# First full version of a hand-synchronised two-layer kernel: gated recurrence, top-2 mixture of experts, causal attention and a per-sequence expert FFN

A Trainium2 kernel in raw Bass, reviewed for correctness before it was run.

## The reference

~~~python
import numpy as np
import jax
import jax.numpy as jnp
def _softmax(x, axis=-1):
    return jax.nn.softmax(x, axis=axis)
def _gelu(x):
    return jax.nn.gelu(x, approximate=True)
def _silu(x):
    return jax.nn.silu(x)
def _sigmoid(x):
    return jax.nn.sigmoid(x)
def _layernorm(x, axis=-1, eps=1e-05):
    m = jnp.mean(x, axis=axis, keepdims=True)
    v = jnp.var(x, axis=axis, keepdims=True)
    return (x - m) / jnp.sqrt(v + eps)
def _scatter_add(tgt, idx, src, axis=0):
    return tgt.at[idx].add(src)
def _segment_sum(src, seg, n):
    return jax.ops.segment_sum(src, seg, n)
kernel_name = 'mk_seq_preln_d2_jaxref_r8_2ea513'
def setup_inputs(seed: int=0):
    np.random.seed(seed)
    _w = jnp.asarray
    def _L0_attn_setup():
        import jax, jax.numpy as jnp
        import numpy as np
        D_MODEL = 128
        B, S = (4, 512)
        def _linear_scan(x_scan, a):
            def combine(l, r):
                al, xl = l
                ar, xr = r
                return (al * ar, ar * xl + xr)
            _, h = jax.lax.associative_scan(combine, (a, x_scan), axis=1)
            return h
        key = jax.random.key(seed)
        ks = jax.random.split(key, 4)
        scale = 1.0 / np.sqrt(D_MODEL)
        return {'x': jax.random.normal(ks[0], (B, S, D_MODEL), dtype=jnp.float32), 'Wg': jax.random.normal(ks[1], (D_MODEL, D_MODEL), dtype=jnp.float32) * scale, 'bg': jnp.zeros((D_MODEL,), dtype=jnp.float32), 'Wv': jax.random.normal(ks[2], (D_MODEL, D_MODEL), dtype=jnp.float32) * scale, 'bv': jnp.zeros((D_MODEL,), dtype=jnp.float32), 'Wd': jax.random.normal(ks[3], (D_MODEL, D_MODEL), dtype=jnp.float32) * scale, 'bd': jnp.ones((D_MODEL,), dtype=jnp.float32)}
    _L0_attn_in = _L0_attn_setup()
    def _L0_ffn_setup():
        import jax, jax.numpy as jnp
        import numpy as np
        DIM = 128
        HIDDEN = 256
        N_EXPERTS = 8
        TOP_K = 2
        EPS = 1e-06
        def rms_norm(x, scale, eps=EPS):
            ms = jnp.mean(jnp.square(x.astype(jnp.float32)), axis=-1, keepdims=True)
            s = scale.astype(jnp.float32) * jax.lax.rsqrt(ms + eps)
            return x * s.astype(x.dtype)
        def moe_linear(xf, ids, W):
            E = W.shape[0]
            out = jnp.zeros((xf.shape[0], W.shape[1]), dtype=xf.dtype)
            for e in range(E):
                out = out + jnp.where((ids == e)[:, None], xf @ W[e].T, 0.0)
            return out
        key = jax.random.key(seed)
        k1, k2, k3, k4 = jax.random.split(key, 4)
        x = jax.random.normal(k1, (4, 512, DIM), dtype=jnp.float32)
        norm_scale = jnp.ones((DIM,), dtype=jnp.float32)
        w_router = jax.random.normal(k2, (N_EXPERTS, DIM), dtype=jnp.float32) / np.sqrt(DIM)
        lim_up = np.sqrt(6.0 / (DIM + 2 * HIDDEN))
        w_up = jax.random.uniform(k3, (N_EXPERTS, 2 * HIDDEN, DIM), dtype=jnp.float32, minval=-lim_up, maxval=lim_up)
        lim_dn = np.sqrt(6.0 / (HIDDEN + DIM))
        w_down = jax.random.uniform(k4, (N_EXPERTS, DIM, HIDDEN), dtype=jnp.float32, minval=-lim_dn, maxval=lim_dn)
        return {'x': x, 'norm_scale': norm_scale, 'w_router': w_router, 'w_up': w_up, 'w_down': w_down}
    _L0_ffn_in = _L0_ffn_setup()
    def _L1_attn_setup():
        import jax, jax.numpy as jnp
        import numpy as np
        H = 8
        D = 64
        E = 128
        def sinusoidal_pe(T, d, dtype=jnp.float32):
            pos = jnp.arange(T, dtype=jnp.float32)[:, None]
            div = jnp.exp(jnp.arange(0, d, 2, dtype=jnp.float32) * (-np.log(10000.0) / d))
            ang = pos * div
            pe = jnp.stack([jnp.sin(ang), jnp.cos(ang)], axis=-1).reshape(T, d)
            return pe.astype(dtype)
        key = jax.random.key(seed)
        k1, k2, k3 = jax.random.split(key, 3)
        B, T = (2, 256)
        x = jax.random.normal(k1, (B, T, E), dtype=jnp.float32)
        Wqkv = jax.random.normal(k2, (3 * H * D, E), dtype=jnp.float32) * (1.0 / np.sqrt(E))
        Wo = jax.random.normal(k3, (E, H * D), dtype=jnp.float32) * (1.0 / np.sqrt(H * D))
        return {'x': x, 'Wqkv': Wqkv, 'Wo': Wo}
    _L1_attn_in = _L1_attn_setup()
    def _L1_ffn_setup():
        import jax, jax.numpy as jnp
        import numpy as np
        D_MODEL = 128
        D_FF = 512
        NUM_EXPERTS = 8
        B, N = (16, 128)
        key = jax.random.key(seed)
        ks = jax.random.split(key, 7)
        s_in = 1.0 / np.sqrt(D_MODEL)
        s_ff = 1.0 / np.sqrt(D_FF)
        return {'x': jax.random.normal(ks[0], (B, N, D_MODEL), dtype=jnp.float32), 'Wr': jax.random.uniform(ks[1], (D_MODEL, NUM_EXPERTS), jnp.float32, -s_in, s_in), 'br': jax.random.uniform(ks[2], (NUM_EXPERTS,), jnp.float32, -s_in, s_in), 'W1': jax.random.uniform(ks[3], (NUM_EXPERTS, D_MODEL, D_FF), jnp.float32, -s_in, s_in), 'b1': jax.random.uniform(ks[4], (NUM_EXPERTS, D_FF), jnp.float32, -s_in, s_in), 'W2': jax.random.uniform(ks[5], (NUM_EXPERTS, D_FF, D_MODEL), jnp.float32, -s_ff, s_ff), 'b2': jax.random.uniform(ks[6], (NUM_EXPERTS, D_MODEL), jnp.float32, -s_ff, s_ff)}
    _L1_ffn_in = _L1_ffn_setup()
    _d = {'L0_attn_x': _L0_attn_in['x'], 'L0_attn_Wg': _L0_attn_in['Wg'], 'L0_attn_bg': _L0_attn_in['bg'], 'L0_attn_Wv': _L0_attn_in['Wv'], 'L0_attn_bv': _L0_attn_in['bv'], 'L0_attn_Wd': _L0_attn_in['Wd'], 'L0_attn_bd': _L0_attn_in['bd'], 'L0_ffn_norm_scale': _L0_ffn_in['norm_scale'], 'L0_ffn_w_router': _L0_ffn_in['w_router'], 'L0_ffn_w_up': _L0_ffn_in['w_up'], 'L0_ffn_w_down': _L0_ffn_in['w_down'], 'L1_attn_Wqkv': _L1_attn_in['Wqkv'], 'L1_attn_Wo': _L1_attn_in['Wo'], 'L1_ffn_Wr': _L1_ffn_in['Wr'], 'L1_ffn_br': _L1_ffn_in['br'], 'L1_ffn_W1': _L1_ffn_in['W1'], 'L1_ffn_b1': _L1_ffn_in['b1'], 'L1_ffn_W2': _L1_ffn_in['W2'], 'L1_ffn_b2': _L1_ffn_in['b2']}
    _x0 = _d['L0_attn_x']
    _d['L0_attn_x'] = jax.random.normal(jax.random.fold_in(jax.random.key(seed), 1), (2, 1024, 128), dtype=_x0.dtype)
    del _x0
    return _d
def reference(L0_attn_x, L0_attn_Wg, L0_attn_bg, L0_attn_Wv, L0_attn_bv, L0_attn_Wd, L0_attn_bd, L0_ffn_norm_scale, L0_ffn_w_router, L0_ffn_w_up, L0_ffn_w_down, L1_attn_Wqkv, L1_attn_Wo, L1_ffn_Wr, L1_ffn_br, L1_ffn_W1, L1_ffn_b1, L1_ffn_W2, L1_ffn_b2):
    def _L0_attn_ref(x, Wg, bg, Wv, bv, Wd, bd):
        import jax, jax.numpy as jnp
        import numpy as np
        D_MODEL = 128
        B, S = (4, 512)
        def _linear_scan(x_scan, a):
            def combine(l, r):
                al, xl = l
                ar, xr = r
                return (al * ar, ar * xl + xr)
            _, h = jax.lax.associative_scan(combine, (a, x_scan), axis=1)
            return h
        g = jnp.einsum('bsd,de->bse', x, Wg) + bg
        v = jnp.einsum('bsd,de->bse', x, Wv) + bv
        d = jnp.einsum('bsd,de->bse', x, Wd) + bd
        x_scan = jax.nn.sigmoid(g) * jnp.tanh(v)
        a = 0.001 + 0.998 * jax.nn.sigmoid(d)
        return _linear_scan(x_scan, a)
    def _L0_ffn_ref(x, norm_scale, w_router, w_up, w_down):
        import jax, jax.numpy as jnp
        import numpy as np
        DIM = 128
        HIDDEN = 256
        N_EXPERTS = 8
        TOP_K = 2
        EPS = 1e-06
        def rms_norm(x, scale, eps=EPS):
            ms = jnp.mean(jnp.square(x.astype(jnp.float32)), axis=-1, keepdims=True)
            s = scale.astype(jnp.float32) * jax.lax.rsqrt(ms + eps)
            return x * s.astype(x.dtype)
        def moe_linear(xf, ids, W):
            E = W.shape[0]
            out = jnp.zeros((xf.shape[0], W.shape[1]), dtype=xf.dtype)
            for e in range(E):
                out = out + jnp.where((ids == e)[:, None], xf @ W[e].T, 0.0)
            return out
        B, S, D = x.shape
        skip = x
        xn = rms_norm(x, norm_scale)
        scores = (xn @ w_router.T).astype(jnp.float32)
        scores_topk, idx = jax.lax.top_k(scores, TOP_K)
        weights = jax.nn.softmax(scores_topk, axis=-1)
        xf = jnp.broadcast_to(xn[..., None, :], (B, S, TOP_K, D)).reshape(-1, D)
        ids = idx.reshape(-1)
        up = moe_linear(xf, ids, w_up)
        u, gate = jnp.split(up, 2, axis=-1)
        h = u * jax.nn.silu(gate)
        down = moe_linear(h, ids, w_down)
        down = down.reshape(B, S, TOP_K, D)
        out = jnp.sum(down * weights[..., None].astype(down.dtype), axis=-2)
        return out + skip
    def _L1_attn_ref(x, Wqkv, Wo):
        import jax, jax.numpy as jnp
        import numpy as np
        H = 8
        D = 64
        E = 128
        def sinusoidal_pe(T, d, dtype=jnp.float32):
            pos = jnp.arange(T, dtype=jnp.float32)[:, None]
            div = jnp.exp(jnp.arange(0, d, 2, dtype=jnp.float32) * (-np.log(10000.0) / d))
            ang = pos * div
            pe = jnp.stack([jnp.sin(ang), jnp.cos(ang)], axis=-1).reshape(T, d)
            return pe.astype(dtype)
        B, T, _ = x.shape
        qkv = jnp.einsum('bte,fe->btf', x, Wqkv)
        qkv = qkv.reshape(B, T, H, 3 * D)
        q, k, v = jnp.split(qkv, 3, axis=-1)
        q = q.transpose(0, 2, 1, 3)
        k = k.transpose(0, 2, 1, 3)
        v = v.transpose(0, 2, 1, 3)
        pe = sinusoidal_pe(T, D, q.dtype)
        q = q + pe[None, None]
        k = k + pe[None, None]
        causal = jnp.tril(jnp.ones((T, T), dtype=bool))
        scores = jnp.einsum('bhtd,bhsd->bhts', q, k) / jnp.sqrt(jnp.asarray(D, q.dtype))
        scores = jnp.where(causal[None, None], scores, jnp.asarray(-jnp.inf, q.dtype))
        probs = jax.nn.softmax(scores, axis=-1)
        attn = jnp.einsum('bhts,bhsd->bhtd', probs, v)
        out = attn.transpose(0, 2, 1, 3).reshape(B, T, H * D)
        out = jnp.einsum('btf,ef->bte', out, Wo)
        return out
    def _L1_ffn_ref(x, Wr, br, W1, b1, W2, b2):
        import jax, jax.numpy as jnp
        import numpy as np
        D_MODEL = 128
        D_FF = 512
        NUM_EXPERTS = 8
        B, N = (16, 128)
        scores = jnp.einsum('bh,he->be', x.mean(axis=1), Wr) + br
        top1 = jnp.argmax(scores, axis=-1)
        w1 = W1[top1]
        c1 = b1[top1]
        w2 = W2[top1]
        c2 = b2[top1]
        h = jax.nn.relu(jnp.einsum('bnh,bhf->bnf', x, w1) + c1[:, None, :])
        out = jnp.einsum('bnf,bfh->bnh', h, w2) + c2[:, None, :]
        return out
    x = L0_attn_x
    x = x + _L0_attn_ref(_layernorm(x, axis=-1), L0_attn_Wg, L0_attn_bg, L0_attn_Wv, L0_attn_bv, L0_attn_Wd, L0_attn_bd)
    x = x + _L0_ffn_ref(_layernorm(x, axis=-1), L0_ffn_norm_scale, L0_ffn_w_router, L0_ffn_w_up, L0_ffn_w_down)
    x = x + _L1_attn_ref(_layernorm(x, axis=-1), L1_attn_Wqkv, L1_attn_Wo)
    x = x + _L1_ffn_ref(_layernorm(x, axis=-1), L1_ffn_Wr, L1_ffn_br, L1_ffn_W1, L1_ffn_b1, L1_ffn_W2, L1_ffn_b2)
    return x
_drawn_inputs = setup_inputs
def setup_inputs(seed=0):
    import zlib
    import numpy as np
    out = dict(_drawn_inputs(seed))
    spreads = {'L0_attn_bg': (0.0, 0.421),
     'L0_attn_bv': (0.0, 0.1),
     'L0_attn_bd': (1.0, 0.2),
     'L0_ffn_norm_scale': (1.0, 0.2)}
    factors = {'L1_ffn_b1': 6.125, 'L1_ffn_b2': 4.911}
    for name, (base, spread) in spreads.items():
        noise = np.random.default_rng([zlib.crc32(name.encode()), seed]).standard_normal(out[name].shape)
        drawn = base * np.exp(spread * noise) if base else spread * noise
        out[name] = jnp.asarray(drawn.astype(out[name].dtype))
    for name, factor in factors.items():
        out[name] = (out[name] * factor).astype(out[name].dtype)
    return out
~~~

## The kernel

A first version; none has passed the check yet.

The kernel runs both pre-norm layers in one launch and keeps the residual stream in SBUF throughout. Each engine has its own program, and about eighty semaphores order them. Attention computes a row maximum with rounded float32r scores. It then adds the negated maximum to the transposed scores through a 65th contraction row, and a ones column in the values yields the softmax denominator. Loads, expert weights, probability tiles and PSUM banks are double- or triple-buffered so that the engines overlap.

~~~python
from contextlib import ExitStack
import concourse.bass as bass
from concourse import mybir
F32 = mybir.dt.float32
F32R = mybir.dt.float32r
BF16 = mybir.dt.bfloat16
U32 = mybir.dt.uint32
ALU = mybir.AluOpType
ACT = mybir.ActivationFunctionType
AX_X = mybir.AxisListType.X
P = 128
D = 128
B, T = 2, 1024
NT = B * T // P
TB = T // P
G = 512
NG = B * T // G
GB = T // G
TG = G // P
EPS_LN, EPS_RMS = 1e-5, 1e-6
NE, HID = 8, 256
HC = HID // P
NH, HD = 8, 64
NP = B * NH // 2
NHD = B * NH
FF = 512
FC = FF // P
PT_RING = 3
STEPS = [(g, j, max(G * g, P * j), G * (g + 1) - max(G * g, P * j)) for g in range(GB) for j in range(TG * (g + 1))]
NS = len(STEPS)
CHUNKS = [(i, c, min(G, P * (i + 1) - G * c)) for i in range(TB) for c in range(i // TG + 1)]
NC = len(CHUNKS)
MAX_AT = [[0], [1], [2], [3], [4, 5], [6, 7], [8, 9], [10, 11], [], [], [], []]
PROJ_AT = {0: 0, 2: 1, 4: 2, 6: 3}
def mixed_layers_kernel(nc, x, wg, wv0, wd, gate_bias, ns, wr0, wexp, wqk, wv, wo, wr1, br1, wffn, b2,
                        ident_d, mask_d, maskt_d, pe_d, iota_d, out):
    with ExitStack() as ctx:
        def sb(name, shape, dt=F32):
            return ctx.enter_context(nc.sbuf_tensor(name, shape, dt))
        def pb(name):
            return ctx.enter_context(nc.psum_tensor(name, [P, G], F32))
        def sem(name):
            return ctx.enter_context(nc.semaphore(name))
        xres = sb("xres", [P, NT, D])
        xn = sb("xn", [P, NT, D])
        xrms = sb("xrms", [P, NT, D])
        xT = sb("xT", [P, B * T])
        stats = sb("stats", [P, NT, 6])
        mv = sb("mv", [P, NT, 2])
        rstd = sb("rstd", [P, NT])
        rtmp = sb("rtmp", [P, 4, NT])
        rrms = sb("rrms", [P, NT])
        mhalf = sb("mhalf", [P, NT])
        ident = sb("ident", [P, P])
        identb = sb("identb", [P, P], BF16)
        mask = sb("mask", [P, P])
        maskt = sb("maskt", [P, P])
        maskb = sb("maskb", [P, P], BF16)
        masktb = sb("masktb", [P, P], BF16)
        pe = sb("pe", [P, T])
        iota = sb("iota", [P, NE])
        ones = sb("ones", [P, P])
        w_rec = sb("w_rec", [P, 3, D])
        rec_bias = sb("rec_bias", [P, 3])
        ns_sb = sb("ns_sb", [P, 1])
        wr0_sb = sb("wr0_sb", [P, NE])
        wexp_sb = sb("wexp_sb", [P, 2, 2 * HID + HC * D])
        wqk_sb = sb("wqk_sb", [P, NH // 2, 2 * P])
        wv_sb = sb("wv_sb", [P, NH * HD])
        wo_sb = sb("wo_sb", [P, FC, D])
        wr1_sb = sb("wr1_sb", [P, NE])
        br1_sb = sb("br1_sb", [1, NE])
        wffn_sb = sb("wffn_sb", [P, B, FF + FC * D + FC])
        b2_sb = sb("b2_sb", [1, B, D])
        scores = sb("scores", [P, NT, NE])
        top = sb("top", [P, NT, 8])
        topi = sb("topi", [P, NT, 8], U32)
        topf = sb("topf", [P, NT, 2])
        gap = sb("gap", [P, NT])
        egap = sb("egap", [P, NT])
        prob = sb("prob", [P, 2, NT])
        chosen = sb("chosen", [P, 2, NT, NE])
        cw = sb("cw", [P, NT, NE])
        vals = sb("vals", [P, NT, NH, HD + 1])
        qk = sb("qk", [P, 2, 2, 2, T])
        qkr = sb("qkr", [P, 2, 2, T], F32R)
        pt = sb("pt", [P, PT_RING, G])
        att = sb("att", [P, NT, NH * HD])
        mx = sb("mx", [P, 2, TB, 2])
        mfin = sb("mfin", [P, 2, TB])
        nmt = sb("nmt", [TB, 2, P])
        rden = sb("rden", [P, 2, TG])
        attT = sb("attT", [P, 2, FC, P])
        mean_sb = sb("mean_sb", [P, B])
        sc1 = sb("sc1", [1, B, NE])
        top1 = sb("top1", [1, B, 8])
        top1i = sb("top1i", [1, B, 8], U32)
        early = att[:].rearrange("p t f -> p (t f)")
        sig = early[:, 0:2 * G].rearrange("p (a n) -> p a n", a=2)
        tnh = early[:, 2 * G:4 * G].rearrange("p (a n) -> p a n", a=2)
        dec = early[:, 4 * G:6 * G].rearrange("p (a n) -> p a n", a=2)
        scan_in = early[:, 6 * G:8 * G].rearrange("p (a n) -> p a n", a=2)
        hT = early[:, 8 * G:12 * G]
        flat = qk[:].rearrange("p a b c n -> p (a b c n)")
        silu = flat[:, 0:2 * G].rearrange("p (a n) -> p a n", a=2)
        hid = flat[:, 2 * G:6 * G].rearrange("p (a n) -> p a n", a=4)
        hid2 = flat[:, 8 * G:16 * G].rearrange("p (a c n) -> p a c n", a=2, c=FC)
        bank = [pb(f"bank{i}") for i in range(8)]
        ld_x, ld_w = sem("ld_x"), sem("ld_w")
        ld_exp = [sem("ld_exp0"), sem("ld_exp1")]
        ld_ffn = [sem("ld_ffn0"), sem("ld_ffn1")]
        consts = sem("consts")
        bn = [sem(f"bn{s}") for s in range(4)]
        mvr = [sem(f"mv{s}") for s in range(4)]
        ve = [sem(f"ve{s}") for s in range(4)]
        rs = [sem(f"rstd{s}") for s in range(4)]
        xnr = [sem(f"xn{s}") for s in range(4)]
        tr = [sem(f"tr{s}") for s in range(4)]
        xtr = [sem(f"xt{s}") for s in range(4)]
        proj0, gates = sem("proj0"), sem("gates")
        dvs = sem("dvs")
        scanned, back, res1 = sem("scanned"), sem("back"), sem("res1")
        rms = sem("rms")
        rout, gapr, egr, cwr = sem("rout"), sem("gapr"), sem("egr"), sem("cwr")
        up, si, hd, dn, cmb = sem("up"), sem("si"), sem("hd"), sem("dn"), sem("cmb")
        vp, vr = sem("vp"), sem("vr")
        pj, qkd, hi = sem("pj"), sem("qkd"), sem("hi")
        mp, mr, mf, mt, nm, mrow = sem("mp"), sem("mr"), sem("mf"), sem("mt"), sem("nm"), sem("mrow")
        st, ex, pv, den, on = sem("st"), sem("ex"), sem("pv"), sem("den"), sem("on")
        ot, otr, yo, res3 = sem("ot"), sem("otr"), sem("yo"), sem("res3")
        mn, mnr, sc, idx = sem("mn"), sem("mnr"), sem("sc"), sem("idx")
        h2, h2r, y2, res4, stored = sem("h2"), sem("h2r"), sem("y2"), sem("res4"), sem("stored")
        x_v = x.rearrange("(t p) d -> p t d", p=P)
        out_v = out.rearrange("(t p) d -> p t d", p=P)
        loads = [(w_rec[:, 0, :], wg), (w_rec[:, 1, :], wv0), (w_rec[:, 2, :], wd), (rec_bias[:], gate_bias),
                 (ident[:], ident_d), (ns_sb[:], ns), (wr0_sb[:], wr0), (iota[:], iota_d),
                 (mask[:], mask_d), (maskt[:], maskt_d), (pe[:], pe_d),
                 (wqk_sb[:], wqk), (wv_sb[:], wv), (wo_sb[:], wo), (wr1_sb[:], wr1), (br1_sb[:], br1)]
        ALL_W = 16 * len(loads)
        block = ctx.enter_context(nc.Block())
        @block.sync
        def _(sp):
            for g in range(NG):
                sp.dma_start(xres[:, TG * g:TG * (g + 1), :], x_v[:, TG * g:TG * (g + 1), :]).then_inc(ld_x, 16)
            for e in range(NE):
                if e >= 2:
                    sp.wait_ge(dn, (e - 1) * NG)
                sp.dma_start(wexp_sb[:, e % 2, :], wexp[e]).then_inc(ld_exp[e % 2], 16)
            for n in range(NHD):
                sp.wait_ge(nm, n + 1)
                a, pr = n % 2, n // 2
                sp.dma_start(qk[HD:HD + 1, pr % 2, a, 0, :], nmt[:, a, :]).then_inc(mrow, 16)
            for b in range(B):
                sp.wait_ge(idx, 2 * (b + 1))
                e = sp.value_load(top1i[0:1, b, 0:1], min_val=0, max_val=NE - 1)
                sp.dma_start(wffn_sb[:, b, :], wffn[bass.ds(e, 1)].rearrange("a p n -> (a p) n")).then_inc(ld_ffn[b], 16)
                sp.dma_start(b2_sb[:, b, :], b2[bass.ds(e, 1), :]).then_inc(ld_ffn[b], 16)
            for g in range(NG):
                sp.wait_ge(res4, g + 1)
                sp.dma_start(out_v[:, TG * g:TG * (g + 1), :], xres[:, TG * g:TG * (g + 1), :]).then_inc(stored, 16)
            sp.wait_ge(stored, 16 * NG)
        @block.gpsimd
        def _(pool):
            nc.gpsimd.memset(mhalf[:], -0.5).then_inc(consts, 1)
            nc.gpsimd.memset(ones[:], 1.0).then_inc(consts, 1)
            nc.gpsimd.memset(vals[:, :, :, HD:HD + 1], 1.0).then_inc(consts, 1)
            nc.gpsimd.memset(mx[:], -3.0e38).then_inc(consts, 1)
            pool.wait_ge(consts, 4)
            for s in range(4):
                for b in range(B):
                    t = slice(TB * b, TB * (b + 1))
                    k = 6 * b if s == 1 else 2 * b
                    pool.wait_ge(mvr[s], TB * (b + 1))
                    nc.gpsimd.tensor_scalar_add(rtmp[:, 0, t], mv[:, t, 1], EPS_LN).then_inc(ve[s], 1)
                    pool.wait_ge(ve[s], k + 1)
                    nc.gpsimd.tensor_tensor(rstd[:, t], rtmp[:, 0, t], mhalf[:, t], ALU.pow).then_inc(rs[s], 1)
                    if s != 1:
                        pool.wait_ge(rs[s], b + 1)
                        nc.gpsimd.tensor_copy(rtmp[:, 1, t], rstd[:, t]).then_inc(ve[s], 1)
                        continue
                    pool.wait_ge(rs[1], b + 1)
                    nc.gpsimd.tensor_tensor(rtmp[:, 1, t], rstd[:, t], rstd[:, t], ALU.mult).then_inc(ve[s], 1)
                    pool.wait_ge(ve[s], k + 2)
                    nc.gpsimd.tensor_tensor(rtmp[:, 2, t], rtmp[:, 1, t], mv[:, t, 1], ALU.mult).then_inc(ve[s], 1)
                    pool.wait_ge(ve[s], k + 3)
                    nc.gpsimd.tensor_scalar_add(rtmp[:, 3, t], rtmp[:, 2, t], EPS_RMS).then_inc(ve[s], 1)
                    pool.wait_ge(ve[s], k + 4)
                    nc.gpsimd.tensor_tensor(rtmp[:, 1, t], rtmp[:, 3, t], mhalf[:, t], ALU.pow).then_inc(ve[s], 1)
                    pool.wait_ge(ve[s], k + 5)
                    nc.gpsimd.tensor_tensor(rrms[:, t], rtmp[:, 1, t], rstd[:, t], ALU.mult).then_inc(ve[s], 1)
        @block.scalar
        def _(act):
            for dst, src in loads:
                act.dma_start(dst, src).then_inc(ld_w, 16)
            act.wait_ge(ld_w, ALL_W)
            nc.scalar.copy(identb[:], ident[:]).then_inc(consts, 1)
            nc.scalar.copy(maskb[:], mask[:]).then_inc(consts, 1)
            nc.scalar.copy(masktb[:], maskt[:]).then_inc(consts, 1)
            def turn(s, g, scale=1.0):
                act.wait_ge(tr[s], g + 1)
                nc.scalar.activation(xT[:, G * g:G * (g + 1)], bank[g % 2][:], ACT.Copy, scale=scale).then_inc(xtr[s], 1)
            def recurrent_gates(g):
                act.wait_ge(proj0, g + 1)
                if g >= 2:
                    act.wait_ge(scanned, g - 1)
                for w, (dst, func) in enumerate(((sig, ACT.Sigmoid), (tnh, ACT.Tanh), (dec, ACT.Sigmoid))):
                    nc.scalar.activation(dst[:, g % 2, :], bank[2 + w][:], func,
                                         bias=rec_bias[:, w:w + 1]).then_inc(gates, 1)
            turn(0, 0)
            for g in range(NG):
                if g + 1 < NG:
                    turn(0, g + 1)
                recurrent_gates(g)
            for g in range(NG):
                turn(1, g, ns_sb[:, 0:1])
            act.wait_ge(gapr, 1)
            nc.scalar.activation(egap[:], gap[:], ACT.Exp).then_inc(egr, 1)
            for u in range(NE * NG * HC):
                act.wait_ge(up, u + 1)
                if u >= 2:
                    act.wait_ge(hd, u - 1)
                nc.scalar.activation(silu[:, u % 2, :], bank[2 + 2 * (u % 2)][:], ACT.Silu).then_inc(si, 1)
            for g in range(NG):
                turn(2, g)
            for t in range(NT):
                act.wait_ge(vp, t + 1)
                nc.scalar.copy(vals[:, t, :, 0:HD], bank[2 + t % 2][:].rearrange("p (h d) -> p h d", h=NH)).then_inc(vr, 1)
            for n in range(NHD):
                for k, (g, j, q0, w) in enumerate(STEPS):
                    u = NS * n + k
                    act.wait_ge(st, u + 1)
                    if u >= PT_RING:
                        act.wait_ge(pv, u - PT_RING + 1)
                    nc.scalar.activation(pt[:, u % PT_RING, 0:w], bank[2 + u % 2][:, 0:w], ACT.Exp,
                                         scale=HD ** -0.5).then_inc(ex, 1)
            for t in range(NT):
                act.wait_ge(ot, t + 1)
                if t >= 2:
                    act.wait_ge(yo, t - 1)
                nc.scalar.copy(attT[:, t % 2].rearrange("p c n -> p (c n)"), bank[t % 2][:]).then_inc(otr, 1)
            for g in range(NG):
                turn(3, g)
            for g in range(NG):
                b = g // GB
                act.wait_ge(ld_ffn[b], 32)
                for c in range(FC):
                    u = FC * g + c
                    act.wait_ge(h2, u + 1)
                    if g >= 2:
                        act.wait_ge(y2, g - 1)
                    nc.scalar.activation(hid2[:, g % 2, c, :], bank[2 + u % 2][:], ACT.Relu,
                                         bias=wffn_sb[:, b, FF + FC * D + c:FF + FC * D + c + 1]).then_inc(h2r, 1)
        @block.vector
        def _(dve):
            links = [0]
            def link(ins):
                links[0] += 1
                ins.then_inc(dvs, 1)
                dve.wait_ge(dvs, links[0])
            def norm_stats(s, b):
                for t in range(TB * b, TB * (b + 1)):
                    nc.vector.bn_stats(stats[:, t, :], xres[:, t, :]).then_inc(bn[s], 1)
                dve.wait_ge(bn[s], TB * (b + 1))
                for t in range(TB * b, TB * (b + 1)):
                    nc.vector.bn_aggr(mv[:, t, :], stats[:, t, :]).then_inc(mvr[s], 1)
            def norm_apply(s, b):
                dve.wait_ge(rs[s], b + 1)
                dve.wait_ge(mvr[s], TB * (b + 1))
                for t in range(TB * b, TB * (b + 1)):
                    nc.vector.tensor_scalar(xn[:, t, :], xres[:, t, :], mv[:, t, 0:1], rstd[:, t:t + 1],
                                            ALU.subtract, ALU.mult).then_inc(xnr[s], 1)
            for b in range(B):
                dve.wait_ge(ld_x, 16 * GB * (b + 1))
                norm_stats(0, b)
            for b in range(B):
                norm_apply(0, b)
            def residual1(g):
                dve.wait_ge(back, g + 1)
                tg = slice(TG * g, TG * (g + 1))
                nc.vector.tensor_tensor(xres[:, tg, :], xres[:, tg, :],
                                        bank[g % 2][:].rearrange("p (t d) -> p t d", t=TG), ALU.add).then_inc(res1, 1)
            for g in range(NG):
                dve.wait_ge(gates, 3 * (g + 1))
                nc.vector.tensor_tensor(scan_in[:, g % 2, :], sig[:, g % 2, :], tnh[:, g % 2, :], ALU.mult).then_inc(dvs, 1)
                nc.vector.tensor_scalar(dec[:, g % 2, :], dec[:, g % 2, :], 0.998, 0.001, ALU.mult, ALU.add).then_inc(dvs, 1)
                links[0] += 2
                dve.wait_ge(dvs, links[0])
                if g % GB:
                    dve.wait_ge(scanned, g)
                first = 0.0 if g % GB == 0 else hT[:, G * g - 1:G * g]
                nc.vector.tensor_tensor_scan(hT[:, G * g:G * (g + 1)], dec[:, g % 2, :], scan_in[:, g % 2, :], first,
                                             ALU.mult, ALU.add).then_inc(scanned, 1)
            for g in range(NG):
                residual1(g)
            for b in range(B):
                dve.wait_ge(res1, GB * (b + 1))
                norm_stats(1, b)
            for b in range(B):
                norm_apply(1, b)
                dve.wait_ge(ve[1], 6 * (b + 1))
                for t in range(TB * b, TB * (b + 1)):
                    nc.vector.tensor_scalar(xrms[:, t, :], xres[:, t, :], mv[:, t, 0:1], rrms[:, t:t + 1],
                                            ALU.subtract, ALU.mult).then_inc(rms, 1)
            dve.wait_ge(rout, 1)
            link(nc.vector.tensor_copy(scores[:], bank[6][:, 0:NT * NE].rearrange("p (t e) -> p t e", t=NT)))
            for t in range(NT):
                ins = nc.vector.max(top[:, t, :], scores[:, t, :])
            link(ins)
            for t in range(NT):
                ins = nc.vector.max_index(topi[:, t, :], top[:, t, :], scores[:, t, :])
            nc.vector.tensor_tensor(gap[:], top[:, :, 1], top[:, :, 0], ALU.subtract).then_inc(gapr, 1)
            link(ins)
            link(nc.vector.tensor_copy(topf[:], topi[:, :, 0:2]))
            for r in range(2):
                ins = nc.vector.tensor_tensor(chosen[:, r], iota[:].unsqueeze(1).to_broadcast([P, NT, NE]),
                                              topf[:, :, r:r + 1].to_broadcast([P, NT, NE]), ALU.is_equal)
            dve.wait_ge(egr, 1)
            link(nc.vector.tensor_scalar(prob[:, 1, :], egap[:], 1.0, None, ALU.add))
            link(nc.vector.reciprocal(prob[:, 0, :], prob[:, 1, :]))
            link(nc.vector.tensor_tensor(prob[:, 1, :], prob[:, 0, :], egap[:], ALU.mult))
            for r in range(2):
                ins = nc.vector.tensor_tensor(chosen[:, r], chosen[:, r],
                                              prob[:, r, :].unsqueeze(2).to_broadcast([P, NT, NE]), ALU.mult)
            link(ins)
            nc.vector.tensor_tensor(cw[:], chosen[:, 0], chosen[:, 1], ALU.add).then_inc(cwr, 1)
            dve.wait_ge(xnr[1], NT)
            link(nc.vector.tensor_tensor(xres[:], xres[:], xn[:], ALU.add))
            dve.wait_ge(cwr, 1)
            def combine(e, g):
                u = NG * e + g
                dve.wait_ge(dn, u + 1)
                if e:
                    dve.wait_ge(cmb, u - NG + 1)
                for i in range(TG):
                    t = TG * g + i
                    ins = nc.vector.scalar_tensor_tensor(xres[:, t, :], bank[6 + u % 2][:, D * i:D * (i + 1)],
                                                         cw[:, t, e:e + 1], xres[:, t, :], ALU.mult, ALU.add)
                ins.then_inc(cmb, 1)
            for e in range(NE):
                for g in range(NG):
                    for c in range(HC):
                        u = (e * NG + g) * HC + c
                        dve.wait_ge(si, u + 1)
                        if u >= 4:
                            dve.wait_ge(dn, u // HC - 1)
                        nc.vector.tensor_tensor(hid[:, u % 4, :], bank[3 + 2 * (u % 2)][:], silu[:, u % 2, :],
                                                ALU.mult).then_inc(hd, 1)
                    if e or g:
                        combine((e * NG + g - 1) // NG, (g - 1) % NG)
            combine(NE - 1, NG - 1)
            dve.wait_ge(cmb, NE * NG)
            for b in range(B):
                norm_stats(2, b)
            for b in range(B):
                norm_apply(2, b)
            def evacuate(pr, r):
                dve.wait_ge(pj, 4 * pr + r + 1)
                half = slice(G * (r % 2), G * (r % 2 + 1))
                for a in range(2):
                    rows = slice(HD * a, HD * (a + 1))
                    ins = nc.vector.tensor_tensor(qk[0:HD, pr % 2, a, r // 2, half], bank[6][rows, :], pe[rows, half], ALU.add)
                ins.then_inc(qkd, 1)
            def rounded(pr, a):
                dve.wait_ge(qkd, 4 * (pr + 1))
                if pr:
                    dve.wait_ge(mp, NC * (2 * (pr - 1) + a + 1))
                for r in range(2):
                    nc.vector.tensor_copy(qkr[0:HD, a, r, :], qk[0:HD, pr % 2, a, r, :]).then_inc(hi, 1)
            def max_chunk(n, m):
                i, c, w = CHUNKS[m]
                dve.wait_ge(mp, NC * n + m + 1)
                nc.vector.tensor_reduce(mx[:, n % 2, i, c:c + 1], bank[(NC * n + m) % 2][:, 0:w], AX_X,
                                        ALU.max).then_inc(mr, 1)
            def max_final(n):
                dve.wait_ge(mr, NC * (n + 1))
                nc.vector.tensor_reduce(mfin[:, n % 2, :], mx[:, n % 2], AX_X, ALU.max).then_inc(mf, 1)
            def max_row(n):
                dve.wait_ge(mt, n + 1)
                if n >= 2:
                    dve.wait_ge(mrow, 16 * (n - 1))
                nc.vector.tensor_scalar(nmt[:, n % 2, :], bank[7][0:TB, 0:P], -1.0, None, ALU.mult).then_inc(nm, 1)
            def normalise(n, g):
                b, h = n // NH, n % NH
                dve.wait_ge(pv, NS * n + (TG if g == 0 else NS))
                o = bank[4 + g][:, 0:TG * (HD + 1)].rearrange("p (t d) -> p t d", t=TG)
                nc.vector.reciprocal(rden[:, g, :], o[:, :, HD]).then_inc(den, 1)
                dve.wait_ge(den, 2 * n + g + 1)
                nc.vector.tensor_tensor(att[:, TB * b + TG * g:TB * b + TG * (g + 1), HD * h:HD * (h + 1)], o[:, :, 0:HD],
                                        rden[:, g, :].unsqueeze(2).to_broadcast([P, TG, HD]), ALU.mult).then_inc(on, 1)
            dve.wait_ge(consts, 7)
            dve.wait_ge(ld_w, ALL_W)
            for r in range(4):
                evacuate(0, r)
            rounded(0, 0)
            rounded(0, 1)
            for m in range(NC):
                max_chunk(0, m)
            max_final(0)
            max_row(0)
            for n in range(NHD):
                pr = n // 2 + 1
                nxt = n % 2 == 0 and pr < NP
                for k in range(NS):
                    if n + 1 < NHD:
                        for m in MAX_AT[k]:
                            max_chunk(n + 1, m)
                        if k == 8:
                            max_final(n + 1)
                        if k == 9:
                            max_row(n + 1)
                    if nxt and k in PROJ_AT:
                        evacuate(pr, PROJ_AT[k])
                    if nxt and k == 9:
                        rounded(pr, 0)
                    if nxt and k == 10:
                        rounded(pr, 1)
                    if k == 5:
                        normalise(n, 0)
                normalise(n, 1)
            for g in range(NG):
                dve.wait_ge(yo, TG * (g + 1))
                tg = slice(TG * g, TG * (g + 1))
                nc.vector.tensor_tensor(xres[:, tg, :], xres[:, tg, :],
                                        bank[4 + g % 2][:].rearrange("p (t d) -> p t d", t=TG), ALU.add).then_inc(res3, 1)
                if g % GB == GB - 1:
                    dve.wait_ge(res3, g + 1)
                    norm_stats(3, g // GB)
                    norm_apply(3, g // GB)
            for b in range(B):
                dve.wait_ge(mn, b + 1)
                nc.vector.tensor_scalar(mean_sb[:, b:b + 1], bank[6 + b][:, 0:1], 1.0 / T, None, ALU.mult).then_inc(mnr, 1)
                dve.wait_ge(sc, b + 1)
                link(nc.vector.tensor_tensor(sc1[:, b, :], bank[6 + b][0:1, 8:8 + NE], br1_sb[:], ALU.add))
                nc.vector.max(top1[:, b, :], sc1[:, b, :]).then_inc(idx, 1)
                dve.wait_ge(idx, 2 * b + 1)
                nc.vector.max_index(top1i[:, b, :], top1[:, b, :], sc1[:, b, :]).then_inc(idx, 1)
            for g in range(NG):
                dve.wait_ge(y2, g + 1)
                tg = slice(TG * g, TG * (g + 1))
                nc.vector.tensor_tensor(xres[:, tg, :], xres[:, tg, :],
                                        bank[4 + g % 2][:].rearrange("p (t d) -> p t d", t=TG), ALU.add).then_inc(res4, 1)
        @block.tensor
        def _(pe_):
            mm = nc.tensor.matmul
            def turn(s, g, src):
                for i in range(TG):
                    t = TG * g + i
                    ins = nc.tensor.transpose(bank[g % 2][:, P * i:P * (i + 1)], src[:, t, :], ident[:])
                ins.then_inc(tr[s], 1)
            pe_.wait_ge(ld_w, ALL_W)
            def turn0(g):
                pe_.wait_ge(xnr[0], TG * (g + 1))
                if g >= 2:
                    pe_.wait_ge(xtr[0], g - 1)
                turn(0, g, xn)
            turn0(0)
            for g in range(NG):
                if g + 1 < NG:
                    turn0(g + 1)
                pe_.wait_ge(xtr[0], g + 1)
                if g:
                    pe_.wait_ge(gates, 3 * g)
                for w in range(3):
                    ins = mm(bank[2 + w][:], w_rec[:, w, :], xT[:, G * g:G * (g + 1)], start=True, stop=True)
                ins.then_inc(proj0, 1)
            for g in range(NG):
                pe_.wait_ge(scanned, g + 1)
                if g >= 2:
                    pe_.wait_ge(res1, g - 1)
                for i in range(TG):
                    t = TG * g + i
                    ins = nc.tensor.transpose(bank[g % 2][:, P * i:P * (i + 1)], hT[:, P * t:P * (t + 1)], ident[:])
                ins.then_inc(back, 1)
            for g in range(NG):
                pe_.wait_ge(rms, TG * (g + 1))
                pe_.wait_ge(res1, min(g + 3, NG))
                if g >= 2:
                    pe_.wait_ge(xtr[1], g - 1)
                turn(1, g, xrms)
            for g in range(NG):
                pe_.wait_ge(xtr[1], g + 1)
                for t in range(TG * g, TG * (g + 1)):
                    ins = mm(bank[6][:, NE * t:NE * (t + 1)], xT[:, P * t:P * (t + 1)], wr0_sb[:], start=True, stop=True)
            ins.then_inc(rout, 1)
            def expert_down(v):
                e, g = v // NG, v % NG
                pe_.wait_ge(hd, HC * (v + 1))
                if v == 0:
                    pe_.wait_ge(cwr, 1)
                if v >= 2:
                    pe_.wait_ge(cmb, v - 1)
                for c in range(HC):
                    for i in range(TG):
                        ins = mm(bank[6 + v % 2][:, D * i:D * (i + 1)], hid[:, (HC * v + c) % 4, P * i:P * (i + 1)],
                                 wexp_sb[:, e % 2, 2 * HID + D * c:2 * HID + D * (c + 1)],
                                 start=(c == 0 and i == 0), stop=(c == HC - 1), skip_group_check=True)
                ins.then_inc(dn, 1)
            for e in range(NE):
                pe_.wait_ge(ld_exp[e % 2], 16 * (e // 2 + 1))
                for g in range(NG):
                    for c in range(HC):
                        u = (e * NG + g) * HC + c
                        if u >= 2:
                            pe_.wait_ge(hd, u - 1)
                        for w in range(2):
                            f = HID * (1 - w) + P * c
                            ins = mm(bank[2 + 2 * (u % 2) + w][:], wexp_sb[:, e % 2, f:f + P], xT[:, G * g:G * (g + 1)],
                                     start=True, stop=True)
                        ins.then_inc(up, 1)
                    if e or g:
                        expert_down(e * NG + g - 1)
            expert_down(NE * NG - 1)
            for g in range(NG):
                pe_.wait_ge(xnr[2], TG * (g + 1))
                if g >= 2:
                    pe_.wait_ge(xtr[2], g - 1)
                turn(2, g, xn)
            for t in range(NT):
                pe_.wait_ge(xtr[2], t // TG + 1)
                if t >= 2:
                    pe_.wait_ge(vr, t - 1)
                mm(bank[2 + t % 2][:], xT[:, P * t:P * (t + 1)], wv_sb[:], start=True, stop=True).then_inc(vp, 1)
            pe_.wait_ge(vr, NT)
            pe_.wait_ge(consts, 7)
            def project(pr, r):
                b, col = pr // (NH // 2), P * (r // 2)
                if pr or r:
                    pe_.wait_ge(qkd, 4 * pr + r)
                tok = T * b + G * (r % 2)
                mm(bank[6][:], wqk_sb[:, pr % (NH // 2), col:col + P], xT[:, tok:tok + G], start=True, stop=True).then_inc(pj, 1)
            def max_chunk(n, m):
                i, c, w = CHUNKS[m]
                u = NC * n + m
                last = c == i // TG
                if m == 0:
                    pe_.wait_ge(hi, 4 * (n // 2) + 2 * (n % 2) + 2)
                if u >= 2:
                    pe_.wait_ge(mr, u - 1)
                ins = mm(bank[u % 2][:, 0:w], qkr[0:HD, n % 2, 0, P * i:P * (i + 1)],
                         qkr[0:HD, n % 2, 1, G * c:G * c + w], start=True, stop=not last)
                if last:
                    ins = mm(bank[u % 2][:, w - P:w], identb[:], maskb[:], start=False, stop=True, skip_group_check=True)
                ins.then_inc(mp, 1)
            def max_turn(n):
                pe_.wait_ge(mf, n + 1)
                if n:
                    pe_.wait_ge(nm, n)
                nc.tensor.transpose(bank[7][0:TB, 0:P], mfin[:, n % 2, :], ident[:]).then_inc(mt, 1)
            def score(n, k):
                g, j, q0, w = STEPS[k]
                u = NS * n + k
                pr, a = n // 2, n % 2
                if k == 0:
                    pe_.wait_ge(mrow, 16 * (n + 1))
                if u >= 2:
                    pe_.wait_ge(ex, u - 1)
                diag = q0 == P * j
                ins = mm(bank[2 + u % 2][:, 0:w], qk[0:HD + 1, pr % 2, a, 1, P * j:P * (j + 1)],
                         qk[0:HD + 1, pr % 2, a, 0, q0:q0 + w], start=True, stop=not diag)
                if diag:
                    ins = mm(bank[2 + u % 2][:, 0:P], identb[:], masktb[:], start=False, stop=True, skip_group_check=True)
                ins.then_inc(st, 1)
            def weigh(n, k):
                g, j, q0, w = STEPS[k]
                u = NS * n + k
                b, h = n // NH, n % NH
                pe_.wait_ge(ex, u + 1)
                if j == 0 and n:
                    pe_.wait_ge(on, 2 * (n - 1) + g + 1)
                for i in range(w // P):
                    at = (q0 - G * g) // P + i
                    ins = mm(bank[4 + g][:, (HD + 1) * at:(HD + 1) * (at + 1)], pt[:, u % PT_RING, P * i:P * (i + 1)],
                             vals[:, TB * b + j, h, :], start=(j == 0 and i == 0), stop=(j == TG * g + at),
                             skip_group_check=True)
                ins.then_inc(pv, 1)
            for r in range(4):
                project(0, r)
            for m in range(NC):
                max_chunk(0, m)
            max_turn(0)
            for n in range(NHD):
                pr = n // 2 + 1
                nxt = n % 2 == 0 and pr < NP
                for k in range(NS):
                    score(n, k)
                    if k:
                        weigh(n, k - 1)
                    elif n:
                        weigh(n - 1, NS - 1)
                    if n + 1 < NHD:
                        for m in MAX_AT[k]:
                            max_chunk(n + 1, m)
                        if k == 8:
                            max_turn(n + 1)
                    if nxt and k in PROJ_AT:
                        project(pr, PROJ_AT[k])
            weigh(NHD - 1, NS - 1)
            def turn_out(t):
                b = t // TB
                pe_.wait_ge(on, 2 * NH * (b + 1))
                if t >= 2:
                    pe_.wait_ge(otr, t - 1)
                for c in range(FC):
                    ins = nc.tensor.transpose(bank[t % 2][:, P * c:P * (c + 1)], att[:, t, P * c:P * (c + 1)], ident[:])
                ins.then_inc(ot, 1)
            turn_out(0)
            for t in range(NT):
                if t + 1 < NT:
                    turn_out(t + 1)
                g, i = t // TG, t % TG
                pe_.wait_ge(otr, t + 1)
                if g >= 2 and i == 0:
                    pe_.wait_ge(res3, g - 1)
                for c in range(FC):
                    ins = mm(bank[4 + g % 2][:, D * i:D * (i + 1)], attT[:, t % 2, c, :], wo_sb[:, c, :],
                             start=(c == 0), stop=(c == FC - 1))
                ins.then_inc(yo, 1)
            for g in range(NG):
                pe_.wait_ge(xnr[3], TG * (g + 1))
                if g >= 2:
                    pe_.wait_ge(xtr[3], g - 1)
                turn(3, g, xn)
                if g % GB == GB - 1:
                    b = g // GB
                    for t in range(TB * b, TB * (b + 1)):
                        ins = mm(bank[6 + b][:, 0:1], xn[:, t, :], ones[:, 0:1], start=(t == TB * b), stop=(t == TB * (b + 1) - 1))
                    ins.then_inc(mn, 1)
                    pe_.wait_ge(mnr, b + 1)
                    mm(bank[6 + b][0:1, 8:8 + NE], mean_sb[:, b:b + 1], wr1_sb[:], start=True, stop=True).then_inc(sc, 1)
            for g in range(NG):
                b = g // GB
                pe_.wait_ge(xtr[3], g + 1)
                pe_.wait_ge(ld_ffn[b], 32)
                for c in range(FC):
                    u = FC * g + c
                    if u >= 2:
                        pe_.wait_ge(h2r, u - 1)
                    mm(bank[2 + u % 2][:], wffn_sb[:, b, P * c:P * (c + 1)], xT[:, G * g:G * (g + 1)],
                       start=True, stop=True).then_inc(h2, 1)
                if g >= 2:
                    pe_.wait_ge(res4, g - 1)
                pe_.wait_ge(h2r, FC * (g + 1))
                for i in range(TG):
                    dst = bank[4 + g % 2][:, D * i:D * (i + 1)]
                    for c in range(FC):
                        mm(dst, hid2[:, g % 2, c, P * i:P * (i + 1)], wffn_sb[:, b, FF + D * c:FF + D * (c + 1)],
                           start=(c == 0), stop=False)
                    ins = mm(dst, ones[0:1, :], b2_sb[:, b, :], start=False, stop=True)
                ins.then_inc(y2, 1)
def kernel(L0_attn_x, L0_attn_Wg, L0_attn_bg, L0_attn_Wv, L0_attn_bv, L0_attn_Wd, L0_attn_bd, L0_ffn_norm_scale,
           L0_ffn_w_router, L0_ffn_w_up, L0_ffn_w_down, L1_attn_Wqkv, L1_attn_Wo, L1_ffn_Wr, L1_ffn_br, L1_ffn_W1,
           L1_ffn_b1, L1_ffn_W2, L1_ffn_b2):
    import numpy as np
    import concourse.bacc as bacc
    from concourse.bass_utils import run_bass_kernel_spmd
    def arr(a):
        return np.ascontiguousarray(np.asarray(a))
    wqkv = arr(L1_attn_Wqkv).reshape(NH // 2, 2, 3, HD, D)
    wqk = wqkv[:, :, 0:2].transpose(4, 0, 2, 1, 3).reshape(D, NH // 2, 2 * P)
    wv = wqkv[:, :, 2].transpose(3, 0, 1, 2).reshape(D, NH * HD)
    w_up = arr(L0_ffn_w_up).transpose(0, 2, 1)
    w_down = arr(L0_ffn_w_down).reshape(NE, D, HC, P).transpose(0, 3, 2, 1).reshape(NE, P, HC * D)
    w2 = arr(L1_ffn_W2).reshape(NE, FC, P, D).transpose(0, 2, 1, 3).reshape(NE, P, FC * D)
    b1 = arr(L1_ffn_b1).reshape(NE, FC, P).transpose(0, 2, 1)
    pos = np.arange(T, dtype=np.float32)[:, None]
    div = np.exp(np.arange(0, HD, 2, dtype=np.float32) * np.float32(-np.log(10000.0) / HD)).astype(np.float32)
    ang = (pos * div).astype(np.float32)
    table = np.stack([np.sin(ang), np.cos(ang)], axis=-1).reshape(T, HD).astype(np.float32)
    late = np.triu(np.full((P, P), -3.0e38, np.float32), 1)
    arrays = {
        "x": arr(L0_attn_x).reshape(B * T, D), "wg": arr(L0_attn_Wg), "wv0": arr(L0_attn_Wv), "wd": arr(L0_attn_Wd),
        "gate_bias": np.stack([arr(L0_attn_bg), arr(L0_attn_bv), arr(L0_attn_bd)], axis=1),
        "ns": arr(L0_ffn_norm_scale).reshape(D, 1), "wr0": arr(L0_ffn_w_router).T,
        "wexp": np.concatenate([w_up, w_down], axis=2), "wqk": wqk, "wv": wv,
        "wo": arr(L1_attn_Wo).T.reshape(FC, P, D).transpose(1, 0, 2), "wr1": arr(L1_ffn_Wr),
        "br1": arr(L1_ffn_br).reshape(1, NE),
        "wffn": np.concatenate([arr(L1_ffn_W1), w2, b1], axis=2), "b2": arr(L1_ffn_b2),
        "ident_d": np.eye(P, dtype=np.float32), "mask_d": late, "maskt_d": late.T,
        "pe_d": np.concatenate([table.T, table.T], axis=0),
        "iota_d": np.tile(np.arange(NE, dtype=np.float32), (P, 1)),
    }
    arrays = {k: np.ascontiguousarray(v) for k, v in arrays.items()}
    nc = bacc.Bacc("TRN2", target_bir_lowering=False, num_devices=1)
    args = [nc.dram_tensor(k, v.shape, mybir.dt.from_np(v.dtype), kind="ExternalInput").ap() for k, v in arrays.items()]
    args.append(nc.dram_tensor("out", (B * T, D), F32, kind="ExternalOutput").ap())
    mixed_layers_kernel(nc, *args)
    r = run_bass_kernel_spmd(nc, [arrays], core_ids=[0])
    return r.results[0]["out"].reshape(B, T, D)
~~~

## The check

The check is the build for the chip, then a run in the instruction-level simulator with its race detector on. The run must end, and the outputs must be finite and agree with the reference within bounds. The ways it can end:

A. it passes
B. a data race: two accesses to the same memory (SBUF, PSUM or DRAM) that nothing orders, a PSUM bank conflict among them
C. a semaphore race: a wait that different increments can meet, or an increment or clear that is not ordered with a wait and can change what the wait sees
D. deadlock or hang: instructions wait on each other for ever, whether the build finds the cycle, the simulator stops, or the run times out
E. NaN or inf turns up in an output or on the way
F. wrong values: finite, but they differ from the reference by more than the check allows
G. a read of memory that was never written or still holds another tile's data, or an access out of bounds
H. the build refuses the kernel: no space, an operand or instruction that the hardware rules do not allow, or a check of the builder such as low-precision accumulation
I. the chip stops the program with an error

## The review, before the run

**Semaphores with more than one producer.** `consts` receives four increments from GpSimd memsets and three from ScalarE copies (`identb`, `maskb`, `masktb`). The waits for 7 need every increment and are sound. `pool.wait_ge(consts, 4)` is an intermediate value. One memset plus three ScalarE copies also makes 4, and nothing orders the copies after that wait. The weight loads make the bad order unlikely in time, but the program does not exclude it.

`ld_x` has the same shape. Four loads go out back to back on one semaphore, and VectorE waits for `16 * GB * (b + 1)`, which is 32 on the first trip. The Trainium skill (DMA: Bandwidth & Descriptors) says that DMAs from one issuing engine need not complete in order and that in-flight transfers should not share a semaphore. Increments from groups 2 and 3 could help reach 32. Both waits come at the very start of the run.

**Row 64 of the keys.** `score` contracts `qk[0:HD + 1, pr % 2, a, 1, ...]`, so key row 64 must hold 1.0 for the `-max` row to be added once. `evacuate` writes only `qk[0:HD, ...]`, and the SP DMA writes row 64 of index 0 (the queries) only. The four memsets cover `mhalf`, `ones`, `vals` and `mx`. No instruction writes ones there.
- Head 0 reads flat columns 1024–2047, which hold stale `hid` data. That gives finite but wrong scores.
- Head 1 reads flat columns 3072–4095. `silu` ends at 1024, `hid` at 3072, and `hid2` starts at 4096 and is written only later. These bytes were never written.

This is certain to break the result if the run gets that far.

**Output projection banks.** `turn_out(t)` for batch 0 waits for `on` ≥ 16. The strongest earlier TensorE wait is 30, in `weigh(15, 4)`. `normalise(15, 0)` and `normalise(15, 1)` read banks 4 and 5 and raise `on` to 31 and 32. The projection writes bank 4 from t=0 and bank 5 from t=4, and `on` ≥ 32 is waited for only in `turn_out(8)`. Those reads and writes are unordered: a later data race.

**Checked and found sound.**
- `mrow`: DMA n−1 is issued only after TensorE has seen DMA n−2 land, through `max_turn`, so only one is in flight.
- `ld_exp` has one semaphore per slot, and `dn >= (e - 1) * NG` covers the slot being reused.
- `hid` ring of four: `dn >= u // HC - 1` frees u−4. `silu` and banks 2–5 are guarded by `hd >= u - 1`.
- `pt` ring of three against `pv >= u - 2`; score banks against `ex >= u - 1`.
- `qkr`: `mp >= NC * (2 * (pr - 1) + a + 1)` and `hi` agree.
- `ve` counts: 2 per batch normally, 6 when s = 1.
- `link` and in-order completion cover the router chain.
- The step orders of TensorE and VectorE in the head loop match (PROJ_AT, MAX_AT, k=8/9). No cycle found.
- Accumulation flags: one `start` per bank in `weigh` and `expert_down`, disjoint columns. Sequential groups elsewhere are fine, the masked score groups under the build doubts apart.
- Space: about 196,000 bytes per partition, under 208 KiB; PSUM uses exactly eight banks.
- Layouts of `wqk`, `wexp`, `wffn` and `wo`, both masks, the positional table and the rms formula match the reference. −3e38 stays finite in bf16.

**Build doubts.** The DMA pairs a `[1, 1024]` destination with an `[8, 128]` source. In the masked score groups only the second matmul, which covers 128 columns, has `stop=True`. Either could be refused.

Least trust goes to the intermediate `consts` and `ld_x` waits, because they are reached first. The unset key row comes next.

Chances: A 1%, B 11%, C 46%, D 2%, E 18%, F 3%, G 10%, H 8%, I 1%.

Forecast: C

## The result

The version failed with a semaphore race.

~~~text
SemaphoreRace: DVE (I-1184) waits for semaphore $100 ld_x >= 32, which can be met by SP (I-52) (incremented it to 16), SP (I-53) (incremented it to 32) and also by SP (I-54) (incremented it to 48), SP (I-55) (incremented it to 64): on hardware the wait may pass after either.
~~~

## The repair

A later version passed the same check. Against the failing version:

~~~diff
--- before.py
+++ after.py
@@ -106,10 +106,10 @@
         hid = flat[:, 2 * G:6 * G].rearrange("p (a n) -> p a n", a=4)
         hid2 = flat[:, 8 * G:16 * G].rearrange("p (a c n) -> p a c n", a=2, c=FC)
         bank = [pb(f"bank{i}") for i in range(8)]
-        ld_x, ld_w = sem("ld_x"), sem("ld_w")
+        ld_x, ld_w = [sem("ld_x0"), sem("ld_x1")], sem("ld_w")
         ld_exp = [sem("ld_exp0"), sem("ld_exp1")]
         ld_ffn = [sem("ld_ffn0"), sem("ld_ffn1")]
-        consts = sem("consts")
+        consts, narrowed = sem("consts"), sem("narrowed")
         bn = [sem(f"bn{s}") for s in range(4)]
         mvr = [sem(f"mv{s}") for s in range(4)]
         ve = [sem(f"ve{s}") for s in range(4)]
@@ -118,7 +118,7 @@
         tr = [sem(f"tr{s}") for s in range(4)]
         xtr = [sem(f"xt{s}") for s in range(4)]
         proj0, gates = sem("proj0"), sem("gates")
-        dvs = sem("dvs")
+        dvs, krow = sem("dvs"), sem("krow")
         scanned, back, res1 = sem("scanned"), sem("back"), sem("res1")
         rms = sem("rms")
         rout, gapr, egr, cwr = sem("rout"), sem("gapr"), sem("egr"), sem("cwr")
@@ -141,7 +141,7 @@
         @block.sync
         def _(sp):
             for g in range(NG):
-                sp.dma_start(xres[:, TG * g:TG * (g + 1), :], x_v[:, TG * g:TG * (g + 1), :]).then_inc(ld_x, 16)
+                sp.dma_start(xres[:, TG * g:TG * (g + 1), :], x_v[:, TG * g:TG * (g + 1), :]).then_inc(ld_x[g // GB], 16)
             for e in range(NE):
                 if e >= 2:
                     sp.wait_ge(dn, (e - 1) * NG)
@@ -167,6 +167,11 @@
             nc.gpsimd.memset(mx[:], -3.0e38).then_inc(consts, 1)
             pool.wait_ge(consts, 4)
             for s in range(4):
+                if s == 2:
+                    pool.wait_ge(cmb, NE * NG)
+                    for i in range(4):
+                        nc.gpsimd.memset(qk[HD:HD + 1, i // 2, i % 2, 1, :], 1.0).then_inc(krow, 1)
+                        pool.wait_ge(krow, i + 1)
                 for b in range(B):
                     t = slice(TB * b, TB * (b + 1))
                     k = 6 * b if s == 1 else 2 * b
@@ -193,9 +198,9 @@
             for dst, src in loads:
                 act.dma_start(dst, src).then_inc(ld_w, 16)
             act.wait_ge(ld_w, ALL_W)
-            nc.scalar.copy(identb[:], ident[:]).then_inc(consts, 1)
-            nc.scalar.copy(maskb[:], mask[:]).then_inc(consts, 1)
-            nc.scalar.copy(masktb[:], maskt[:]).then_inc(consts, 1)
+            nc.scalar.copy(identb[:], ident[:]).then_inc(narrowed, 1)
+            nc.scalar.copy(maskb[:], mask[:]).then_inc(narrowed, 1)
+            nc.scalar.copy(masktb[:], maskt[:]).then_inc(narrowed, 1)
             def turn(s, g, scale=1.0):
                 act.wait_ge(tr[s], g + 1)
                 nc.scalar.activation(xT[:, G * g:G * (g + 1)], bank[g % 2][:], ACT.Copy, scale=scale).then_inc(xtr[s], 1)
@@ -270,7 +275,7 @@
                     nc.vector.tensor_scalar(xn[:, t, :], xres[:, t, :], mv[:, t, 0:1], rstd[:, t:t + 1],
                                             ALU.subtract, ALU.mult).then_inc(xnr[s], 1)
             for b in range(B):
-                dve.wait_ge(ld_x, 16 * GB * (b + 1))
+                dve.wait_ge(ld_x[b], 16 * GB)
                 norm_stats(0, b)
             for b in range(B):
                 norm_apply(0, b)
@@ -387,7 +392,7 @@
                 dve.wait_ge(den, 2 * n + g + 1)
                 nc.vector.tensor_tensor(att[:, TB * b + TG * g:TB * b + TG * (g + 1), HD * h:HD * (h + 1)], o[:, :, 0:HD],
                                         rden[:, g, :].unsqueeze(2).to_broadcast([P, TG, HD]), ALU.mult).then_inc(on, 1)
-            dve.wait_ge(consts, 7)
+            dve.wait_ge(consts, 4)
             dve.wait_ge(ld_w, ALL_W)
             for r in range(4):
                 evacuate(0, r)
@@ -521,7 +526,9 @@
                     pe_.wait_ge(vr, t - 1)
                 mm(bank[2 + t % 2][:], xT[:, P * t:P * (t + 1)], wv_sb[:], start=True, stop=True).then_inc(vp, 1)
             pe_.wait_ge(vr, NT)
-            pe_.wait_ge(consts, 7)
+            pe_.wait_ge(consts, 4)
+            pe_.wait_ge(narrowed, 3)
+            pe_.wait_ge(krow, 4)
             def project(pr, r):
                 b, col = pr // (NH // 2), P * (r // 2)
                 if pr or r:
@@ -537,7 +544,7 @@
                 if u >= 2:
                     pe_.wait_ge(mr, u - 1)
                 ins = mm(bank[u % 2][:, 0:w], qkr[0:HD, n % 2, 0, P * i:P * (i + 1)],
-                         qkr[0:HD, n % 2, 1, G * c:G * c + w], start=True, stop=not last)
+                         qkr[0:HD, n % 2, 1, G * c:G * c + w], start=True, stop=True)
                 if last:
                     ins = mm(bank[u % 2][:, w - P:w], identb[:], maskb[:], start=False, stop=True, skip_group_check=True)
                 ins.then_inc(mp, 1)
@@ -556,7 +563,7 @@
                     pe_.wait_ge(ex, u - 1)
                 diag = q0 == P * j
                 ins = mm(bank[2 + u % 2][:, 0:w], qk[0:HD + 1, pr % 2, a, 1, P * j:P * (j + 1)],
-                         qk[0:HD + 1, pr % 2, a, 0, q0:q0 + w], start=True, stop=not diag)
+                         qk[0:HD + 1, pr % 2, a, 0, q0:q0 + w], start=True, stop=True)
                 if diag:
                     ins = mm(bank[2 + u % 2][:, 0:P], identb[:], masktb[:], start=False, stop=True, skip_group_check=True)
                 ins.then_inc(st, 1)
@@ -609,6 +616,8 @@
                     turn_out(t + 1)
                 g, i = t // TG, t % TG
                 pe_.wait_ge(otr, t + 1)
+                if t == 0:
+                    pe_.wait_ge(on, 2 * NHD)
                 if g >= 2 and i == 0:
                     pe_.wait_ge(res3, g - 1)
                 for c in range(FC):
~~~

## Which parts matter

Each of these was run through the same check:

- only the part of the repair at lines 559 to 612 (from `qk[0:HD + 1, pr % 2, a, 0, q0:q0 + w], start=True, stop=not diag)`) of the failing version: failed with a semaphore race, as before
- the repair without its part at lines 170 to 198 (from `for b in range(B):`) of the failing version: failed with a semaphore race ("SemaphoreRace: Activation (I-241) increments semaphore 107:consts from 4 to 5 and is not ordered after Pool (I-158)'s wait for it >= 4, which can be met by Pool (I-153) (incremented it to 1), Pool (I-154) (incremented it to 2), Pool (I-155) (incremented it to 3), Pool (I-156) (incremented it to 4) and also by Pool (I-153) (incremented it to 1), Pool (I-154) (incremented it to 2), Pool (I-155) (incremented it to 3) and this update: on hardware the wait may pass after either.")
- the repair without its part at lines 524 to 540 (from `pe_.wait_ge(consts, 7)`) of the failing version: deadlocked ("DeadlockException: Deadlock detected! / simulate(): machine quiescent with 61 timeline(s) still parked — deadlock: /   core 0 I-1843: parked on SemWait { wait: SyncWait { sync_type: semaphore, id: 156, ant_name: Some("pj"), wait_mode: sem_ge_imm, wait_value: Some(1), wait_reg: None }, receive_overhead_ns: 7 }")

## Why

**The fault.** SyncE loads x in four transfers, and all four raise one semaphore:

`sp.dma_start(xres[:, TG * g:TG * (g + 1), :], x_v[:, TG * g:TG * (g + 1), :]).then_inc(ld_x, 16)`

No wait stands between them, so all four can be in flight together. VectorE then runs `dve.wait_ge(ld_x, 16 * GB * (b + 1))`. GB is `T // G` = 1024 / 512 = 2, so the first trip waits for 16 * 2 * 1 = 32 and the second for 64.

The four loads bring the count to 16, 32, 48 and 64, which are the values the tool lists for SP I-52 to I-55. The wait for 32 is meant to stand for groups 0 and 1. Nothing makes groups 2 and 3 land after groups 0 and 1, so their increments can supply the 32 as well. That is the message: the wait can be met by I-52 and I-53 "and also by" I-54 and I-55.

The wait for 64 needs every increment and is sound. Only the intermediate value is ambiguous.

**The lines that remove it.** The repair makes `ld_x` a list of two, sends each load to `ld_x[g // GB]`, and waits with `dve.wait_ge(ld_x[b], 16 * GB)`. Each semaphore now receives exactly two increments of 16. Reaching 32 therefore needs both loads of that batch and no others. This is a cure: the wait now names the transfers whose bytes are read next. No run removes only these lines. The message and the arithmetic tie them to the failure.

**A second race of the same class.** `consts` takes four increments from GpSimd and three from ScalarE, and `pool.wait_ge(consts, 4)` is an intermediate value. The repair without its part at lines 170 to 198 keeps the ScalarE copies on `consts` (and also lacks the `krow` memsets). It fails because an Activation increment from 4 to 5 is not ordered after Pool's wait for 4. The failing version has the same `consts` lines, so by the code it holds this race too.

The repair moves the three copies to `narrowed`, so 4 becomes the total of `consts`. The waits for 7 then become `consts` 4 on VectorE, and `consts` 4 plus `narrowed` 3 on TensorE.

**The deadlocked run.** Without the part at lines 524 to 540, TensorE keeps `pe_.wait_ge(consts, 7)`, while `consts` stops at 4. In TensorE's order that wait stands before `project(0, 0)`, which makes the first increment of `pj`. In VectorE's order `evacuate(0, 0)` waits for `pj` ≥ 1, the wait the tool prints. VectorE therefore waits for TensorE, and TensorE waits for a count that never comes. This deadlock belongs to the half-applied repair; the failing version does supply 7.

**Lines that have nothing to do with this message.**
- The part at lines 559 to 612 (the `stop=True` in `score` and the wait `on` ≥ `2 * NHD`), applied alone, fails with a semaphore race as before.
- The `krow` memsets write the ones in key row 64, which the failing version never sets.
- The wait for `on` orders the last reads of banks 4 and 5 before the output projection writes them.
- The `stop=True` in `max_chunk` closes a group whose second matmul covers its last 128 columns.

By the code, the missing key row and the missing `on` wait are faults of their own. No run shows what either does alone, nor whether the `stop` changes are needed; all of that is not run.

## On a chip

Yes, it can do harm: VectorE could compute `bn_stats` for batch 0 from x that has not fully landed, which would give wrong means and variances with no error. This rests on the Trainium skill (DMA: Bandwidth & Descriptors), which says the engines of a transfer finish independently and reports stale reads on trn2 when in-flight transfers share one semaphore; this kernel was not run on a chip.

## The review in hindsight

The forecast was right, and the step that decided it matches the tool. The review computed the first trip's wait as 32, saw four loads sent back to back on one semaphore, and wrote: "Increments from groups 2 and 3 could help reach 32."

It treated `consts` first and `ld_x` second. The tool reported `ld_x`, and the run without lines 170 to 198 confirmed `consts` as a second race of the same kind. The closing line placed both waits ahead of the unset key row because they are reached first, which kept the forecast on C.

One point was left open. "Sequential groups elsewhere are fine" stands among the sound items, while the build doubts name masked score groups stopped on only 128 columns. The repair changes those flags, but no run shows whether it had to.

The missing key row and the unordered reads of banks 4 and 5 were also found by reading, and the repair addresses both. Their separate effects are not run.

## What to carry to other kernels

For every semaphore, list all increments that may be outstanding when a wait runs, and ask whether a different subset can reach the awaited value. A wait for the full total leaves no other subset to meet it. For a wait on an intermediate value, check whether the increments must arrive in one order, as the passing version relies on for `xnr`, which VectorE alone raises, or whether the later increments are ordered behind the wait. Back-to-back DMAs on one queue, or two engines sharing a semaphore, do not give either by themselves. When a semaphore is split, recount every wait on it: a left-over wait for the old total deadlocked here.
